# A change to a kernel

A Trainium2 kernel in Tile for eight cores. Each change is traced through the code before it is run; then its result is given, and at the end why.

## The inputs

From the reference program:

~~~python
kernel_name = 'mk_prb_d1_jaxref_r8_53a8ca'
_drawn_inputs = setup_float32
def setup_float32(seed: int=0):
    np.random.seed(seed)
    _w = jnp.asarray
    def _L0_attn_setup():
        import math
        import jax, jax.numpy as jnp
        import numpy as np
        B, T, C, H = (1, 512, 128, 16)
        HD = C // H
        def get_slopes(n):
            def pow2(n):
                start = 2 ** (-2 ** (-(math.log2(n) - 3)))
                return [start * start ** i for i in range(n)]
            if math.log2(n).is_integer():
                return pow2(n)
            cp2 = 2 ** math.floor(math.log2(n))
            return pow2(cp2) + get_slopes(2 * cp2)[0::2][:n - cp2]
        key = jax.random.key(0)
        ks = jax.random.split(key, 5)
        x = jax.random.normal(ks[0], (B, T, C), dtype=jnp.float32)
        mk = lambda k: 0.02 * jax.random.normal(k, (C, C), dtype=jnp.float32)
        return {'x': x, 'Wq': mk(ks[1]), 'bq': jnp.zeros((C,), jnp.float32), 'Wk': mk(ks[2]), 'bk': jnp.zeros((C,), jnp.float32), 'Wv': mk(ks[3]), 'bv': jnp.zeros((C,), jnp.float32), 'Wo': 0.02 / math.sqrt(24) * jax.random.normal(ks[4], (C, C), dtype=jnp.float32), 'bo': jnp.zeros((C,), jnp.float32)}
    _L0_attn_in = _L0_attn_setup()
    def _L0_ffn_setup():
        import jax, jax.numpy as jnp
        import numpy as np
        D_MODEL = 128
        HIDDEN = 512
        NUM_EXPERTS = 8
        TOP_K = 2
        DEPTH = 12
        DEPTH_SCALE = 1.0 / np.sqrt(DEPTH)
        key = jax.random.key(0)
        k_x, k_r, k_g, k_u, k_d = jax.random.split(key, 5)
        s_in = 1.0 / np.sqrt(D_MODEL)
        s_hid = 1.0 / np.sqrt(HIDDEN)
        return {'x': jax.random.normal(k_x, (2, 256, D_MODEL), dtype=jnp.float32), 'Wr': jax.random.normal(k_r, (D_MODEL, NUM_EXPERTS), dtype=jnp.float32) * s_in, 'Wg': jax.random.normal(k_g, (NUM_EXPERTS, D_MODEL, HIDDEN), dtype=jnp.float32) * s_in, 'Wu': jax.random.normal(k_u, (NUM_EXPERTS, D_MODEL, HIDDEN), dtype=jnp.float32) * s_in, 'Wd': jax.random.normal(k_d, (NUM_EXPERTS, HIDDEN, D_MODEL), dtype=jnp.float32) * s_hid}
    _L0_ffn_in = _L0_ffn_setup()
    _d = {'L0_attn_x': _L0_attn_in['x'], 'L0_attn_Wq': _L0_attn_in['Wq'], 'L0_attn_bq': _L0_attn_in['bq'], 'L0_attn_Wk': _L0_attn_in['Wk'], 'L0_attn_bk': _L0_attn_in['bk'], 'L0_attn_Wv': _L0_attn_in['Wv'], 'L0_attn_bv': _L0_attn_in['bv'], 'L0_attn_Wo': _L0_attn_in['Wo'], 'L0_attn_bo': _L0_attn_in['bo'], 'L0_ffn_Wr': _L0_ffn_in['Wr'], 'L0_ffn_Wg': _L0_ffn_in['Wg'], 'L0_ffn_Wu': _L0_ffn_in['Wu'], 'L0_ffn_Wd': _L0_ffn_in['Wd']}
    _x0 = _d['L0_attn_x']
    _d['L0_attn_x'] = jax.random.normal(jax.random.fold_in(jax.random.key(0), 1), (4, 1024, 128), dtype=_x0.dtype)
    del _x0
    return _d
def setup_float32(seed=0):
    import zlib
    import numpy as np
    out = dict(_drawn_inputs(seed))
    spreads = {'L0_attn_bq': (0.0, 0.8),
     'L0_attn_bk': (0.0, 0.8),
     'L0_attn_bv': (0.0, 0.8),
     'L0_attn_bo': (0.0, 0.1)}
    factors = {'L0_attn_Wq': 8.0, 'L0_attn_Wk': 8.0, 'L0_attn_Wv': 8.0, 'L0_attn_Wo': 8.0}
    for name, (base, spread) in spreads.items():
        noise = np.random.default_rng([zlib.crc32(name.encode()), seed]).standard_normal(out[name].shape)
        drawn = base * np.exp(spread * noise) if base else spread * noise
        out[name] = jnp.asarray(drawn.astype(out[name].dtype))
    for name, factor in factors.items():
        out[name] = (out[name] * factor).astype(out[name].dtype)
    return out
def setup_inputs():
    return {k: jnp.asarray(v).astype(jnp.bfloat16) for k, v in setup_float32(0).items()}
~~~

## The kernel

This version passes the check below.

~~~python
import contextlib
import math
import ml_dtypes
import numpy as np
import concourse.bass as bass
from concourse import mybir
BF = mybir.dt.bfloat16
F32 = mybir.dt.float32
U32 = mybir.dt.uint32
AF = mybir.ActivationFunctionType
ALU = mybir.AluOpType
AX = mybir.AxisListType
NH = 16
HD = 8
SC = 1.0 / math.sqrt(8.0)
CAP = 192
HC = CAP // 2
NBF = ml_dtypes.bfloat16
RMIN = 1e-30
RMAX = 1e25
BIG = 1e36
def input_shard_spec():
    return {"L0_attn_x": (("core_a", "core_b"), None, None)}
def _f32cols(a):
    a = np.ascontiguousarray(a.astype(np.float32))
    return a.view(np.uint16).view(NBF)
def _consts():
    slopes = np.array([2.0 ** (-0.5 * (i + 1)) for i in range(NH)], np.float64) * math.sqrt(8.0)
    s_hi = slopes.astype(NBF)
    s_mid = (slopes - s_hi.astype(np.float64)).astype(NBF)
    cc = np.zeros((4, 1024 + 512), NBF)
    k = np.arange(1024)
    q = 2 * np.arange(512)
    for o, v in ((0, k), (1024, q)):
        cc[0, o : o + len(v)] = 1.0
        cc[1, o : o + len(v)] = (v // 8) * 8 - 1024
        cc[2, o : o + len(v)] = v % 8 + 1
        cc[3, o : o + len(v)] = 1.0
    lw = np.zeros((3, 2, 2, 8, 16), NBF)
    for h in range(8):
        for g in range(2):
            a, b = s_hi[8 * g + h], s_mid[8 * g + h]
            lw[0, 1, g, h, 8:10] = 1.0
            lw[1, 1, g, h, 10:12] = 1.0
            lw[2, 1, g, h, 12:15] = 1.0
            lw[2, 0, g, h, 8:12] = np.array([a, b, a, b])
            lw[0:2, 0, g, h, 12] = -a
    lc = np.concatenate([lw.reshape(3, 512), cc[1:4]], axis=1)
    hx = np.zeros((128, 8, 128), NBF)
    for h in range(8):
        hx[16 * h : 16 * h + 16, h] = 1.0
    st = np.zeros((128, CAP + 256), NBF)
    st[:, 0:CAP] = np.arange(CAP)[None, :]
    o = CAP
    st[:, o : o + 128] = (np.arange(128)[:, None] < np.arange(128)[None, :]).astype(np.float32)
    st[:, o + 128 : o + 256] = 1.0
    s2 = np.zeros((128, 8 + 8 + 32), np.float32)
    s2[:, 0:8] = np.arange(8)[None, :]
    s2[:, 8:16] = np.arange(8)[None, :] * CAP
    s2[:, 16:24] = (256 * np.arange(4)[:, None] + np.arange(2)[None, :]).reshape(1, 8) + 2 * np.arange(128)[:, None]
    dyn = np.zeros((2, 128, 64 + 4), NBF)
    for hb in range(2):
        p = np.arange(128)[:, None]
        c = np.arange(64)[None, :]
        dyn[hb, :, 0:64] = np.where(p <= 2 * c + hb, 0.0, -1e30)
        dyn[hb, :, 64:68] = _f32cols(np.tile(np.array([[1.0 - hb, float(hb)]]), (128, 1)))
    fm = np.zeros((2, 128, 1792 + 960), NBF)
    p = np.arange(128)[:, None]
    for hb in range(2):
        fm[hb, :, 0:1792] = np.where(np.arange(1792)[None, :] - 768 <= 2 * p + hb, 0.0, -1e38)
        fm[hb, :, 1792:] = np.where(p <= 2 * (np.arange(960)[None, :] - 448) + hb, 0.0, -1e38)
    return lc, hx, np.eye(128).astype(NBF), st, s2, dyn, fm
def kernel(tc, ins, outs):
    nc = tc.nc
    x = ins["L0_attn_x"]
    out = outs[0]
    lc_np, hx_np, id_np, st_np, s2_np, dyn_np, fm_np = _consts()
    lc_d = nc.inline_tensor(lc_np, name="lc_const")
    hx_d = nc.inline_tensor(hx_np, name="hx_const")
    id_d = nc.inline_tensor(id_np, name="id_const")
    st_d = nc.inline_tensor(st_np, name="st_const")
    s2_d = nc.inline_tensor(s2_np, name="s2_const")
    dyn_d = nc.inline_tensor(dyn_np, name="dyn_const")
    fm_d = nc.inline_tensor(fm_np, name="fm_const")
    zdr = tc.dram_tile([1024, 128], BF, name="zdr")
    tdr = tc.dram_tile([8 * CAP, 1], U32, name="tdr")
    with (
        tc.sbuf_pool(name="cst", bufs=1) as cst,
        tc.sbuf_pool(name="wk", bufs=4) as wk,
        tc.psum_pool(name="ps", bufs=1) as ps,
    ):
        nc.scalar.preload_act_table_set("natural_log_exp_and_others")
        x_sb = cst.tile([128, 2, 4, 128], BF, name="x_sb")
        xv = x[0].rearrange("(a p i) c -> p a i c", a=2, i=4)
        nc.sync.dma_start(out=x_sb[:, 0], in_=xv[:, 0])
        warm = cst.tile([128, 512], BF, name="warm")
        wk_p = cst.tile([128, 2, 8, 16], BF, name="wk_p")
        wq_p = cst.tile([128, 2, 2, 8, 16], BF, name="wq_p")
        lc = cst.tile([4, 512 + 1536], BF, name="lc")
        lw = lc[:, 0:512].rearrange("o (n g h d) -> o n g h d", n=2, g=2, h=8)
        cc = lc[:, 512:2048]
        epsb = cst.tile([128, 1], F32, name="epsb")
        va = [cst.tile([128, 4, 16, 10], BF, name=f"va{a}") for a in range(2)]
        ph = [cst.tile([128, 16, 128], BF, name=f"ph{k}") for k in range(2)]
        nc.vector.memset(lc[0:1, 0:512], 0.0)
        nc.vector.memset(warm[:], 0.0)
        nc.vector.memset(lc[0:1, 512:2048].bitcast(U32), 0x3F803F80)
        nc.vector.memset(epsb[:], -0.5)
        eps5 = cst.tile([128, 1], F32, name="eps5")
        nc.vector.memset(eps5[:], 1e-5)
        nc.vector.memset(wk_p[:], 0.0)
        nc.vector.memset(wq_p[:], 0.0)
        wps = ps.tile([128, 512], F32, name="wps", tag="gu", bufs=4)
        def keep_warm(k):
            for _ in range(k):
                nc.tensor.matmul(wps[:], warm[:, 0:128], warm[:], start=True, stop=True)
        wqkv = cst.tile([128, 3, 128], BF, name="wqkv")
        ident_t = cst.tile([128, 128], BF, name="ident_t")
        ident = ident_t[:]
        hx = cst.tile([128, 8, 128], BF, name="hx")
        for n, k in enumerate(("bq", "bk")):
            nc.scalar.dma_start(out=lw[0:1, n, :, :, 0:8], in_=ins["L0_attn_" + k][:].rearrange("(o g h d) -> o g h d", o=1, g=2, h=8), allow_slow_non_contiguous=True)
        nc.sync.dma_start(out=lc[1:4], in_=lc_d[:, :])
        nc.gpsimd.dma_start(out=wqkv[:, 1, :], in_=ins["L0_attn_Wk"][:, :])
        pid = nc.gpsimd.partition_id()
        dyn = cst.tile([128, 68], BF, name="dyn")
        nc.gpsimd.dma_start(out=dyn[:], in_=dyn_d[bass.ds(pid % 2, 1), :, :].rearrange("o p f -> p (o f)"))
        nc.sync.dma_start(out=ident, in_=id_d[:, :])
        nc.scalar.dma_start(out=x_sb[:, 1], in_=xv[:, 1])
        nc.sync.dma_start(out=wqkv[:, 0, :], in_=ins["L0_attn_Wq"][:, :])
        nc.sync.dma_start(out=hx[:], in_=hx_d[:, :, :])
        nc.sync.dma_start(out=wqkv[:, 2, :], in_=ins["L0_attn_Wv"][:, :])
        for a in range(2):
            nc.gpsimd.memset(va[a][:, :, :, 8:9], 1.0)
        for k in range(2):
            nc.gpsimd.memset(ph[k][:, :, 0:64], 0.0)
        cmask = dyn[:, 0:64]
        sel = dyn[:, 64:68].bitcast(F32)
        st = cst.tile([128, st_np.shape[1]], BF, name="st")
        nc.sync.dma_start(out=st[:], in_=st_d[:, :])
        iota = st[:, 0:CAP]
        tri = st[:, CAP : 128 + CAP]
        ones = st[:, 128 + CAP : 256 + CAP]
        one_row = st[0:1, 128 + CAP : 129 + CAP]
        wr = cst.tile([128, 8], BF, name="wr")
        nc.sync.dma_start(out=wr[:], in_=ins["L0_ffn_Wr"][:, :])
        s2 = cst.tile([128, s2_np.shape[1]], F32, name="s2")
        nc.sync.dma_start(out=s2[:], in_=s2_d[:, :])
        iota8 = s2[:, 0:8]
        ecap = s2[:, 8:16]
        row = cst.tile([128, 4, 2], U32, name="row")
        sidx0 = cst.tile([HC, 16], U32, name="sidx0")
        nc.gpsimd.memset(sidx0[:], 1024)
        wg = cst.tile([128, 8, 512], BF, name="wg")
        wu = cst.tile([128, 8, 512], BF, name="wu")
        wd = cst.tile([128, 8, 4, 128], BF, name="wd")
        bvr = cst.tile([1, 128], BF, name="bvr")
        nc.sync.dma_start(out=bvr[:], in_=ins["L0_attn_bv"][:].rearrange("(o c) -> o c", o=1))
        xq_res = cst.tile([128, 4, 128], BF, name="xq_res")
        x2 = x[0].rearrange("(t p two) c -> two p t c", two=2, p=128)
        wo = cst.tile([128, 128], BF, name="wo")
        bo = cst.tile([128, 128], BF, name="bo")
        gv = ins["L0_ffn_Wg"][:, :, :].rearrange("e p f -> p e f")
        uv = ins["L0_ffn_Wu"][:, :, :].rearrange("e p f -> p e f")
        dv = ins["L0_ffn_Wd"][:, :, :].rearrange("e (k p) c -> p e k c", p=128)
        for e in range(0, 8, 2):
            nc.sync.dma_start(out=wg[:, e : e + 2, :], in_=gv[:, e : e + 2, :])
            nc.sync.dma_start(out=wu[:, e : e + 2, :], in_=uv[:, e : e + 2, :])
            if e == 0:
                nc.sync.dma_start(out=wo[:], in_=ins["L0_attn_Wo"][:, :])
            for ee in (e, e + 1):
                nc.sync.dma_start(out=wd[:, ee], in_=dv[:, ee])
            if e == 0:
                nc.sync.dma_start(out=bo[:], in_=ins["L0_attn_bo"][:].rearrange("(o c) -> o c", o=1).broadcast_to([128, 128]))
        wr2 = cst.tile([128, 2, 8], BF, name="wr2")
        id2 = cst.tile([128, 2, 128], BF, name="id2")
        nc.sync.dma_start(out=zdr[:, :].rearrange("(p k) c -> p (k c)", p=128), in_=warm[:].rearrange("p (o c) -> p o c", o=1).broadcast_to([128, 2, 512]))
        nc.sync.dma_start(out=tdr[:, :].rearrange("(p q) o -> p (q o)", p=HC), in_=sidx0[:])
        stats = cst.tile([128, 8, 6], F32, name="stats")
        mv = [cst.tile([128, 4, 2], F32, name=f"mv{a}") for a in range(2)]
        rstd = [cst.tile([128, 4], F32, name=f"rstd{a}") for a in range(2)]
        lnv = [cst.tile([128, 4], F32, name=f"lnv{a}") for a in range(2)]
        xn = cst.tile([128, 8, 128], BF, name="xn")
        xT = [cst.tile([128, 512], BF, name=f"xT{a}") for a in range(2)]
        kT = [cst.tile([128, 2, 512], BF, name=f"kT{a}") for a in range(2)]
        qs = [cst.tile([128, 2, 256], BF, name=f"qs{a}") for a in range(2)]
        qpad = [[cst.tile([128, 8, 128], BF, name=f"qpad{g}_{t}") for t in range(4)] for g in range(2)]
        kps, qps, xps, vps = {}, {}, {}, {}
        def consts(a, parts="kq"):
            tg = dict(tag="s", bufs=3) if a == 0 else dict(tag="gu", bufs=4)
            if "k" in parts:
                kps[a] = [ps.tile([128, 512], F32, name="kp", **tg) for _ in range(2)]
            if "q" in parts:
                qps[a] = ps.tile([128, 2, 256], F32, name="qp", tag="gu", bufs=4)
            for g in range(2 if "k" in parts else 0):
                nc.tensor.matmul(kps[a][g][:], lw[:, 1, g].rearrange("o h d -> o (h d)"), cc[:, 512 * a : 512 * a + 512], start=True, stop=False, skip_group_check=True)
            for g in range(2 if "q" in parts else 0):
                nc.tensor.matmul(qps[a][:, g, :], lw[:, 0, g].rearrange("o h d -> o (h d)"), cc[:, 1024 + 256 * a : 1280 + 256 * a], start=(g == 0), stop=False, skip_group_check=True)
        def bn(a, lo, hi):
            for i in range(lo, hi):
                nc.vector.bn_stats(stats[:, 4 * a + i, :], x_sb[:, a, i, :])
        def aggr(a):
            for i in range(4):
                nc.vector.bn_aggr(mv[a][:, i, :], stats[:, 4 * a + i, :])
        def rs0():
            nc.scalar.activation(lnv[0][:], mv[0][:, :, 1], AF.Ln, bias=eps5[:])
            nc.scalar.activation(rstd[0][:], lnv[0][:], AF.Exp, scale=-0.5)
        def rs(a):
            nc.gpsimd.tensor_scalar_add(lnv[a][:], mv[a][:, :, 1], 1e-5)
            nc.gpsimd.tensor_tensor(rstd[a][:], lnv[a][:], epsb[:].broadcast_to([128, 4]), ALU.pow)
        def scale_x(a, eng):
            for i in range(4):
                eng.tensor_scalar(xn[:, 4 * a + i, :], x_sb[:, a, i, :], mv[a][:, i, 0:1], rstd[a][:, i : i + 1], ALU.subtract, ALU.mult)
        def flip(a):
            xps[a] = ps.tile([128, 4, 128], BF, name="xT_ps", tag="o" if a == 0 else "gu", bufs=1 if a == 0 else 4)
            for i in range(4):
                nc.tensor.transpose(xps[a][:, i, :], xn[:, 4 * a + i, :], ident)
        def flip2(a, cp):
            cp(xT[a][:].rearrange("c (p i) -> c i p", i=4), xps[a][:])
        def proj_k(a):
            for g in range(2):
                nc.tensor.matmul(kps[a][g][:], wk_p[:, g].rearrange("p h d -> p (h d)"), xT[a][:], start=False, stop=True, skip_group_check=True)
        def proj_q(a):
            ev = xT[a][:].rearrange("p (j two) -> p two j", two=2)
            for g in range(2):
                for par in range(2):
                    nc.tensor.matmul(qps[a][:, g, :], wq_p[:, par, g].rearrange("p h d -> p (h d)"), ev[:, par, :], start=False, stop=(par == 1), skip_group_check=True)
        def proj_v(a):
            vps[a] = ps.tile([128, 4, 128], F32, name="vp", tag="gu", bufs=4)
            for i in range(4):
                nc.tensor.matmul(vps[a][:, i, :], xT[a][:, 128 * i : 128 * i + 128], wqkv[:, 2, :], start=True, stop=True)
        def evac_k(a, g, cp):
            cp(kT[a][:, g, :], kps[a][g][:])
        def evac_q(a):
            nc.vector.tensor_copy(qs[a][:], qps[a][:])
        def evac_v(a):
            nc.scalar.copy(va[a][:, :, :, 0:8], vps[a][:].rearrange("p i (h d) -> p i h d", d=8))
        def pad(eng, g, t):
            q = qs[t // 2][:, g, 128 * (t % 2) : 128 * (t % 2) + 128]
            eng.tensor_tensor(qpad[g][t][:], q.rearrange("p (o q) -> p o q", o=1).broadcast_to([128, 8, 128]), hx[:], ALU.mult)
        bvc = cst.tile([128, 1], F32, name="bvc")
        resid = cst.tile([128, 4, 128], F32, name="resid")
        lg = cst.tile([128, 4, 8], F32, name="lg")
        mx = cst.tile([128, 4, 8], F32, name="mx")
        ix = cst.tile([128, 4, 8], U32, name="ix")
        ixf = cst.tile([128, 4, 2], F32, name="ixf")
        oh = cst.tile([128, 4, 2, 8], F32, name="oh")
        sm = cst.tile([128, 4, 8], BF, name="sm")
        posm = cst.tile([128, 4, 8], F32, name="posm")
        ww = cst.tile([128, 4, 2], F32, name="ww")
        mo = [None] * 4
        xn_own = cst.tile([128, 4, 128], BF, name="xn_own")
        pm = cst.tile([128, 8, 4, CAP], BF, name="pm")
        xg = cst.tile([128, 8, CAP], BF, name="xg")
        yg = cst.tile([128, 4, 2, 128], BF, name="yg")
        base = cst.tile([128, 4, 8], F32, name="base")
        slot = cst.tile([128, 4, 2], F32, name="slot")
        slidx = cst.tile([128, 4, 2], U32, name="slidx")
        sidx = cst.tile([HC, 8, 2], U32, name="sidx")
        def route1():
            lg_ps = ps.tile([128, 4, 8], F32, name="lg_ps", tag="gu", bufs=4)
            xo_ps = ps.tile([128, 4, 128], F32, name="xo_ps", tag="gu", bufs=4)
            for t in range(4):
                ev = xT[t // 2][:, 256 * (t % 2) : 256 * (t % 2) + 256].rearrange("p (j two) -> p two j", two=2)
                for par in range(2):
                    nc.tensor.matmul(lg_ps[:, t, :], ev[:, par, :], wr2[:, par, :], start=(par == 0), stop=(par == 1))
            for t in range(4):
                ev = xT[t // 2][:, 256 * (t % 2) : 256 * (t % 2) + 256].rearrange("p (j two) -> p two j", two=2)
                for par in range(2):
                    nc.tensor.matmul(xo_ps[:, t, :], ev[:, par, :], id2[:, par, :], start=(par == 0), stop=(par == 1))
            nc.vector.tensor_copy(lg[:], lg_ps[:])
            for t in range(4):
                nc.vector.max(mx[:, t, :], lg[:, t, :])
            for t in range(4):
                nc.vector.max_index(ix[:, t, :], mx[:, t, :], lg[:, t, :])
            nc.vector.tensor_copy(ixf[:], ix[:, :, 0:2])
            i8b = iota8.rearrange("p (a b e) -> p a b e", a=1, b=1).broadcast_to([128, 4, 2, 8])
            ixb = ixf[:].rearrange("p t (k o) -> p t k o", o=1).broadcast_to([128, 4, 2, 8])
            nc.vector.tensor_tensor(oh[:], i8b, ixb, ALU.is_equal)
            nc.vector.tensor_tensor(sm[:], oh[:, :, 0, :], oh[:, :, 1, :], ALU.add)
            nc.vector.tensor_copy(xn_own[:], xo_ps[:])
        def route2():
            cum = ps.tile([128, 4, 8], F32, name="cum", tag="gu", bufs=4)
            for t in range(4):
                nc.tensor.matmul(cum[:, t, :], tri, sm[:, t, :], start=True, stop=(t == 0))
                for t2 in range(t):
                    nc.tensor.matmul(cum[:, t, :], ones, sm[:, t2, :], start=False, stop=(t2 == t - 1))
            nc.vector.scalar_tensor_tensor(posm[:], sm[:], -1024.0, cum[:], ALU.mult, ALU.add)
            nc.vector.tensor_scalar_add(posm[:], posm[:], 1024.0)
            ecb = ecap.rearrange("p (a e) -> p a e", a=1).broadcast_to([128, 4, 8])
            nc.vector.tensor_tensor(base[:], cum[:], ecb, ALU.add)
        dl = cst.tile([128, 4], F32, name="dl")
        ex = cst.tile([128, 4], F32, name="ex")
        dn = cst.tile([128, 4], F32, name="dn")
        def route4():
            nc.vector.tensor_tensor(dl[:], mx[:, :, 1], mx[:, :, 0], ALU.subtract)
        def route5():
            nc.scalar.activation(ex[:], dl[:], AF.Exp)
        def route3():
            bb = base[:].rearrange("p t (k e) -> p t k e", k=1).broadcast_to([128, 4, 2, 8])
            nc.vector.tensor_tensor(oh[:], oh[:], bb, ALU.mult)
            nc.vector.tensor_reduce(slot[:], oh[:], AX.X, ALU.add)
            nc.vector.tensor_scalar_min(slot[:], slot[:], float(8 * CAP - 1))
            nc.vector.tensor_copy(slidx[:], slot[:])
            nc.vector.tensor_copy(row[:].rearrange("p t k -> p (t k)"), s2[:, 16:24])
        def invert():
            ws = []
            for t in range(4):
                for k in range(2):
                    i = nc.gpsimd.indirect_dma_start(out=tdr[:, :], out_offset=bass.IndirectOffsetOnAxis(ap=slidx[:, t, k : k + 1], axis=0), in_=row[:, t, k : k + 1], in_offset=None)
                    for prev in ws:
                        tc.declare_no_dep(i.ins, prev.ins, reason="every choice of a token has a slot of its own")
                    ws.append(i)
            i = nc.sync.dma_start(out=sidx[:].rearrange("p e j -> p (e j)"), in_=tdr[:, :].rearrange("(q p) o -> p (q o)", p=HC), allow_slow_non_contiguous=True)
            for prev in ws:
                tc.add_manual_dep(i.ins, prev.ins.name, mybir.DependencyInfo(mybir.DependencyClass.Sync, mybir.DependencyReason.DATA), reason="all slots")
        late = [
            lambda: check_route(),
            lambda: nc.vector.tensor_scalar_add(dn[:], ex[:], 1.0),
            lambda: nc.vector.reciprocal(dn[:], dn[:]),
            lambda: nc.vector.tensor_scalar_mul(ww[:, :, 0], dn[:], float(0.5 / math.sqrt(12.0))),
            lambda: nc.vector.tensor_tensor(ww[:, :, 1], ww[:, :, 0], ex[:], ALU.mult),
        ]
        def build(e, t):
            nc.vector.tensor_scalar(pm[:, e, t, :], iota, posm[:, t, e : e + 1], None, ALU.is_equal)
        gps, yps = {}, {}
        def gather(e):
            gp = ps.tile([128, 2 * CAP], F32, name="gp", tag="gu", bufs=4)
            for ee in range(2):
                for t in range(4):
                    nc.tensor.matmul(gp[:, CAP * ee : CAP * ee + CAP], xn_own[:, t, :], pm[:, e + ee, t, :], start=(t == 0), stop=(t == 3))
            gps[e] = gp
        def gather2(e):
            gp = gps.pop(e)
            nc.vector.tensor_copy(xg[:, e : e + 2, :], gp[:, 0 : 2 * CAP].rearrange("p (k f) -> p k f", k=2))
        hs, gus, sgs = {}, {}, {}
        def chunk_mm(e, m):
            gu = ps.tile([128, 2, CAP], F32, name="gu", tag="gu", bufs=4)
            nc.tensor.matmul(gu[:, 0, :], wg[:, e, 128 * m : 128 * m + 128], xg[:, e, :], start=True, stop=True)
            nc.tensor.matmul(gu[:, 1, :], wu[:, e, 128 * m : 128 * m + 128], xg[:, e, :], start=True, stop=True)
            gus[(e, m)] = gu
        def chunk_act(e, m):
            gu = gus.pop((e, m))
            th = wk.tile([128, CAP], BF, name="th", tag="th", bufs=4)
            nc.scalar.activation(th[:], gu[:, 0, :], AF.Tanh, scale=0.5)
            sg = wk.tile([128, CAP], BF, name="sg", tag="sg", bufs=4)
            nc.vector.scalar_tensor_tensor(sg[:], th[:], 1.0, gu[:, 0, :], ALU.add, ALU.mult)
            sgs[(e, m)] = (sg, gu)
        def chunk_mul(e, m):
            sg, gu = sgs.pop((e, m))
            hh = wk.tile([128, CAP], BF, name="hh", tag="hh", bufs=10)
            nc.vector.tensor_tensor(hh[:], sg[:], gu[:, 1, :], ALU.mult)
            hs[(e, m)] = hh
        def down(e):
            yp = ps.tile([HC, 2, 128], F32, name="yp", tag="gu", bufs=4)
            for j in range(2):
                for m in range(4):
                    nc.tensor.matmul(yp[:, j, :], hs[(e, m)][:, HC * j : HC * j + HC], wd[:, e, m, :], start=(m == 0), stop=(m == 3))
            yps[e] = yp
        def down2(e):
            yp = yps.pop(e)
            ys = wk.tile([HC, 2, 128], BF, name="ys", tag="ys", bufs=8)
            nc.vector.tensor_copy(ys[:], yp[:])
            for j in range(2):
                i = nc.gpsimd.indirect_dma_start(out=zdr[:, :], out_offset=bass.IndirectOffsetOnAxis(ap=sidx[:, e, j : j + 1], axis=0), in_=ys[:, j, :], in_offset=None, bounds_check=1023, oob_is_err=False)
                for prev in scat:
                    tc.declare_no_dep(i.ins, prev.ins, reason="every row has one expert slot")
                scat.append(i)
        scat = []
        order = [1, 0, 3, 2]
        last_t = order[-1]
        def fetch():
            i = nc.sync.dma_start(out=yg[:], in_=zdr[:, :].rearrange("(t p k) c -> p t (k c)", t=4, p=128).rearrange("p t (k c) -> p t k c", k=2))
            for prev in scat:
                tc.add_manual_dep(i.ins, prev.ins.name, mybir.DependencyInfo(mybir.DependencyClass.Sync, mybir.DependencyReason.DATA), reason="all rows")
        fs = {}
        evs = [cst.tile([128, 8, 128], BF, name=f"every{t}") for t in range(4)]
        fins = [cst.tile([128, 128], BF, name=f"fin{t}") for t in range(4)]
        ov = out.rearrange("b (t p two) c -> t p b (two c)", two=2, p=128)
        exch = {}
        coll = contextlib.ExitStack()
        def open_exchange():
            c = coll.enter_context(tc.collective(replica_groups=[list(range(8))], shared_outs=[ev[:] for ev in evs], sems=4))
            for t, sem in zip(order, c.sems):
                exch[t] = (c, sem)
        def store(t, ev, eng):
            return eng.dma_start(out=ov[t], in_=ev.rearrange("p (b two) c -> p b (two c)", two=2))
        def send(t):
            c, sem = exch[t]
            c.remote_dma_broadcast_einops(evs[t][:], fins[t][:], remote_sem=sem, repeat="R p f -> S p R f")
            if t == last_t:
                for q, eng in zip(order, (nc.scalar, nc.scalar, nc.scalar, nc.sync)):
                    receive(q, eng)
                coll.close()
        def receive(t, eng):
            c, sem = exch[t]
            c.wait_inc(sem, 16, acquire=[evs[t][:]])
            i = store(t, evs[t][:], eng)
            if t == order[2]:
                tc.add_manual_dep(i.ins, exch["fin"].ins.name, mybir.DependencyInfo(mybir.DependencyClass.Sync, mybir.DependencyReason.DATA), reason="after the last exchange")
        ul = []
        for t in order:
            us = [("d", 2 * t, g, hh) for g in range(2) for hh in range(2)] + [("h", 2 * t + 1, g, None) for g in range(2)]
            us += [("f", i, g, hh) for i in range(2 * t) for g in range(2) for hh in range(2)]
            for n, u in enumerate(us):
                ul.append((t, n == 0, n == len(us) - 1) + u)
        cm = cmask.rearrange("p (o c) -> p o c", o=1)
        st_s, st_p, st_o = {}, {}, {}
        def emit_s(n):
            t, first, last, kind, i, g, hh = ul[n]
            s = ps.tile([128, 512], F32, name="s", tag="s", bufs=3)
            st_s[n] = s
            kt = kT[i // 4][:, g, 128 * (i % 4) : 128 * (i % 4) + 128]
            if kind == "h":
                nc.tensor.matmul(s[:], kt, qpad[g][t][:, :, 64:128], start=True, stop=False)
                nc.tensor.matmul(s[:], ident, cm.broadcast_to([128, 8, 64]), start=False, stop=True)
            else:
                if kind == "d":
                    nc.tensor.matmul(s[:].rearrange("p (h q) -> p h q", h=4)[:, :, 0:64], ident, cm.broadcast_to([128, 4, 64]), start=True, stop=False, skip_group_check=True)
                nc.tensor.matmul(s[:], kt, qpad[g][t][:, 4 * hh : 4 * hh + 4, :], start=(kind == "f"), stop=True, skip_group_check=True)
        def emit_exp(n):
            t, first, last, kind, i, g, hh = ul[n]
            s = st_s.pop(n)
            if kind == "h":
                p = ph[(t + g) % 2] if False else ph[t % 2][:, 8 * g : 8 * g + 8, :]
                nc.scalar.activation(p[:, :, 64:128], s[:].rearrange("p (h q) -> p h q", h=8), AF.Exp, scale=SC)
            else:
                p = wk.tile([128, 4, 128], BF, name="p", tag="p", bufs=8)
                nc.scalar.activation(p[:], s[:].rearrange("p (h q) -> p h q", h=4), AF.Exp, scale=SC)
            st_p[n] = p
        def emit_pv(n):
            t, first, last, kind, i, g, hh = ul[n]
            if first:
                st_o[t] = ps.tile([128, 16, 9], F32, name="o", tag="o")
            o = st_o[t]
            p = st_p.pop(n)
            for h in range(8 if kind == "h" else 4):
                hd = 8 * g + h if kind == "h" else 8 * g + 4 * hh + h
                nc.tensor.matmul(o[:, hd, :], p[:, h, :], va[i // 4][:, i % 4, hd, 0:9], start=(first and h == 0), stop=True, skip_group_check=True)
        fin_q = []
        flags = cst.tile([128, 96], BF, name="flags")
        bad = cst.tile([128, 128], BF, name="bad")
        big = cst.tile([128, 128], BF, name="big")
        half = cst.tile([128, 16], BF, name="half")
        nc.gpsimd.memset(flags[:], 0.0)
        nc.gpsimd.memset(bad[:], 0.0)
        nc.gpsimd.memset(big[:], BIG)
        def check_route():
            nc.vector.scalar_tensor_tensor(flags[:, 64:96], posm[:].rearrange("p t e -> p (t e)"), CAP - 0.5, sm[:].rearrange("p t e -> p (t e)"), ALU.is_lt, ALU.not_equal)
        def check_sums(t, rec):
            r = rec[:].rearrange("p h o -> p (h o)")
            nc.vector.tensor_scalar(half[:], r, RMAX, 0.5, ALU.is_le, ALU.max)
            dst = bad[:, 0:16] if t == last_t else flags[:, 16 * t : 16 * t + 16]
            nc.vector.scalar_tensor_tensor(dst, r, RMIN, half[:], ALU.is_ge, ALU.not_equal)
        def fold():
            nc.vector.tensor_reduce(bad[:, 16:17], flags[:], AX.X, ALU.max)
        def finish(t):
            o = st_o.pop(t)
            rec = wk.tile([128, 16, 1], F32, name="rec", tag="rec", bufs=2)
            nc.vector.reciprocal(rec[:], o[:, :, 8:9])
            on = wk.tile([128, 16, 8], BF, name="on", tag="on", bufs=2)
            nc.vector.tensor_tensor(on[:], o[:, :, 0:8], rec[:].broadcast_to([128, 16, 8]), ALU.mult)
            check_sums(t, rec)
            box = {}
            def f1():
                oT_ps = ps.tile([128, 128], BF, name="oT_ps", tag="gu", bufs=4)
                nc.tensor.transpose(oT_ps[:], on[:].rearrange("p h d -> p (h d)"), ident)
                oT = wk.tile([128, 128], BF, name="oT", tag="oT", bufs=2)
                nc.vector.tensor_scalar_add(oT[:], oT_ps[:], bvc[:])
                box["oT"] = oT
            def f2():
                f_ps = ps.tile([128, 128], F32, name="f_ps", tag="gu", bufs=4)
                if t == last_t:
                    nc.tensor.matmul(f_ps[:], big[:], bad[:], start=True, stop=False)
                nc.tensor.matmul(f_ps[:], box["oT"][:], wo[:], start=(t != last_t), stop=True)
                if t != last_t:
                    fs[t] = cst.tile([128, 128], F32, name=f"fs{t}")
                    nc.vector.tensor_tensor(fs[t][:], f_ps[:], resid[:, t, :], ALU.add)
                else:
                    fs[t] = f_ps
            fin_q.extend([f1, f2])
            return f1, f2
        def combine():
            def first(t):
                mo[t] = cst.tile([128, 128], F32, name=f"mo{t}")
                base_t = fs[t][:] if t != last_t else resid[:, t, :]
                nc.vector.scalar_tensor_tensor(mo[t][:], yg[:, t, 0, :], ww[:, t, 0:1], base_t, ALU.mult, ALU.add)
            def second(t):
                nc.vector.scalar_tensor_tensor((fins if t != last_t else mo)[t][:], yg[:, t, 1, :], ww[:, t, 1:2], mo[t][:], ALU.mult, ALU.add)
                if t != last_t:
                    send(t)
            first(order[0])
            for q in range(4):
                if q < 3:
                    first(order[q + 1])
                second(order[q])
        n_units = len(ul)
        FIRST = 16
        slot_of = []
        for c in range(32):
            slot_of.append(FIRST + c)
        by_slot = {}
        def at(n, f):
            by_slot.setdefault(n, []).append(f)
        chunks = {}
        for c in range(32):
            chunks.setdefault(slot_of[c], []).append((c // 4, c % 4))
        for e in range(8):
            at(slot_of[4 * e + 3] + 3, lambda e=e: down(e))
            at(slot_of[4 * e + 3] + (3 if e == 7 else 4), lambda e=e: down2(e))
        m_end = slot_of[31] + 4
        at(m_end, fetch)
        for pr in range(1, 4):
            lo, hi = slot_of[8 * (pr - 1)], slot_of[8 * pr] - 3
            items = [(2 * pr + ee, t) for ee in range(2) for t in range(4)]
            if pr == 3:
                lo, hi = lo - 2, hi - 2
            for q, it in enumerate(items):
                at(lo + q * (hi - lo) // 8, lambda it=it: build(*it))
            at(slot_of[8 * pr] - 3, lambda pr=pr: gather(2 * pr))
            at(slot_of[8 * pr] - 2, lambda pr=pr: gather2(2 * pr))
        at(n_units - 14, open_exchange)
        at(n_units - 10, combine)
        at(n_units - 12, fold)
        def misc_pe():
            bvc_ps = ps.tile([128, 1], F32, name="bvc_ps", tag="gu", bufs=4)
            nc.tensor.matmul(bvc_ps[:], bvr[:], one_row, start=True, stop=True)
            nc.vector.tensor_copy(bvc[:], bvc_ps[:])
        at(5, lambda: [nc.gpsimd.tensor_tensor(resid[:, t, :], xq_res[:, t, :], bo[:], ALU.add) for t in range(4)])
        for t in range(0):
            nc.gpsimd.tensor_tensor(resid[:, t, :], xq_res[:, t, :], bo[:], ALU.add)
        act, dve = nc.scalar.copy, nc.vector.tensor_copy
        at(0, lambda: scale_x(1, nc.vector))
        at(1, lambda: flip(1))
        at(2, lambda: flip2(1, dve))
        at(3, route1)
        at(4, lambda: consts(1, "q"))
        at(5, lambda: proj_q(1))
        at(7, route2)
        at(12, lambda: [consts(1, "k"), proj_k(1)])
        for ee in range(2):
            for t in range(4):
                at(8 + (4 * ee + t) // 3, lambda ee=ee, t=t: build(ee, t))
        at(14, lambda: evac_k(1, 0, dve))
        at(15, lambda: evac_k(1, 1, dve))
        at(10, lambda: proj_v(1))
        at(9, lambda: evac_q(1))
        at(11, lambda: evac_v(1))
        at(12, lambda: gather(0))
        at(12, route4)
        at(13, lambda: gather2(0))
        for g in range(2):
            at(12, lambda g=g: pad(nc.gpsimd, g, 3))
            at(18, lambda g=g: pad(nc.gpsimd, g, 2))
        at(13, route5)
        at(13, route3)
        at(14, invert)
        at(15, misc_pe)
        for q, f in enumerate(late):
            at(30 + 2 * q, f)
        E = mybir.EngineType
        with tc.manual_schedule(engines={E.PE, E.Activation, E.DVE, E.Pool}):
            pvn = 0
            keep_warm(9)
            bn(0, 0, 4)
            aggr(0)
            rs0()
            nc.scalar.preload_act_table_set("exp_and_others")
            nc.vector.tensor_copy(wk_p[:, :, :, 0:8], wqkv[:, 1, :].rearrange("p (g h d) -> p g h d", g=2, h=8))
            scale_x(0, nc.vector)
            flip(0)
            flip2(0, act)
            consts(0)
            keep_warm(1)
            for par in range(2):
                nc.vector.tensor_scalar_mul(wq_p[:, par, :, :, 0:8], wqkv[:, 0, :].rearrange("p (g h d) -> p g h d", g=2, h=8), sel[:, par : par + 1])
            bn(1, 0, 4)
            aggr(1)
            for par in range(2):
                nc.gpsimd.tensor_scalar_mul(id2[:, par, :], ident, sel[:, par : par + 1])
            rs(1)
            proj_q(0)
            evac_q(0)
            proj_k(0)
            evac_k(0, 0, act)
            pad(nc.vector, 0, 1)
            evac_k(0, 1, act)
            pad(nc.vector, 1, 1)
            nc.gpsimd.dma_start(out=xq_res[:], in_=x2[bass.ds(pid % 2, 1)].rearrange("o p t c -> (o p) t c"))
            for par in range(2):
                nc.gpsimd.tensor_scalar_mul(wr2[:, par, :], wr[:], sel[:, par : par + 1])
            for g in range(2):
                pad(nc.gpsimd, g, 0)
            proj_v(0)
            evac_v(0)
            emit_s(0)
            emit_s(1)
            for n in range(n_units):
                if n + 2 < n_units:
                    emit_s(n + 2)
                while pvn <= n - 2 and not (ul[pvn][1] and pvn > 0 and pvn > n - 4):
                    emit_pv(pvn)
                    if ul[pvn][2]:
                        finish(ul[pvn][0])
                        for q in range(2):
                            at(n + 2 + 2 * q, lambda: fin_q.pop(0)())
                    pvn += 1
                for c in chunks.get(n, []):
                    chunk_mm(*c)
                emit_exp(n)
                for c in chunks.get(n - 1, []):
                    chunk_act(*c)
                for f in by_slot.get(n, []):
                    f()
                for c in chunks.get(n - 1, []):
                    chunk_mul(*c)
            while pvn < n_units:
                emit_pv(pvn)
                pvn += 1
            while fin_q:
                fin_q.pop(0)()
            finish(last_t)
            while fin_q:
                fin_q.pop(0)()
            exch["fin"] = nc.vector.tensor_tensor(fins[last_t][:], fs[last_t][:], mo[last_t][:], ALU.add)
        send(last_t)
        seen = cst.tile([1, 8, 17], F32, name="seen")
        nseen = cst.tile([1, 1], F32, name="nseen")
        redo = cst.tile([1, 1], U32, name="redo")
        nc.vector.tensor_scalar(seen[:], evs[last_t][0:1, :, 0:17], BIG / 10, None, ALU.is_lt)
        nc.vector.tensor_reduce(nseen[:], seen[:].rearrange("p r c -> p (r c)"), AX.X, ALU.min)
        nc.vector.tensor_scalar(redo[:], nseen[:], 0.5, None, ALU.is_lt)
        again = nc.values_load(redo[0:1, 0:1], min_val=0, max_val=1)
        with tc.If(again != 0, preferred_fallthrough_block=False):
            with tc.sbuf_pool(name="fb", bufs=1) as fb:
                fm = fb.tile([128, 1792 + 960], BF, name="fm")
                nc.gpsimd.dma_start(out=fm[:], in_=fm_d[bass.ds(pid % 2, 1), :, :].rearrange("o p f -> p (o f)"))
                qf = fb.tile([128, 2, 32, 128], BF, name="qf")
                kf = fb.tile([128, 2, 1024], BF, name="kf")
                vf = fb.tile([128, 8, 16, 9], BF, name="vf")
                for g in range(2):
                    for t in range(4):
                        nc.vector.tensor_copy(qf[:, g, 8 * t : 8 * t + 8, :], qpad[g][t][:])
                for a in range(2):
                    nc.vector.tensor_copy(kf[:, :, 512 * a : 512 * a + 512], kT[a][:])
                    nc.vector.tensor_copy(vf[:, 4 * a : 4 * a + 4, :, :], va[a][:, :, :, 0:9])
                rm = fb.tile([128, 2, 32], F32, name="rm")
                with tc.For_i(0, 32) as i:
                    for g in range(2):
                        sb = fb.tile([128, 1024], F32, name="sb", tag="sb", bufs=2)
                        for a in range(2):
                            s = ps.tile([128, 512], F32, name="s", tag="s", bufs=3)
                            nc.tensor.matmul(s[:], qf[:, g, bass.ds(i, 1), :].rearrange("p o q -> p (o q)"), kf[:, g, 512 * a : 512 * a + 512], start=True, stop=True)
                            nc.vector.tensor_tensor(sb[:, 512 * a : 512 * a + 512], s[:], fm[:, bass.ds((3 - i // 8) * 256 + 512 * a, 512)], ALU.add)
                        nc.vector.tensor_reduce(rm[:, g, bass.ds(i, 1)], sb[:], AX.X, ALU.max)
                for g in range(2):
                    for t in range(4):
                        rmt = rm[:, g, 8 * t : 8 * t + 8]
                        mm = fb.tile([128, 8, 16], BF, name="mm", tag="mm", bufs=2)
                        nc.vector.memset(mm[:], 0.0)
                        nc.vector.tensor_scalar_mul(mm[:, :, 13], rmt, -1.0)
                        nc.vector.scalar_tensor_tensor(mm[:, :, 14], rmt, -1.0, mm[:, :, 13], ALU.mult, ALU.subtract)
                        m_ps = ps.tile([128, 128], BF, name="m_ps", tag="gu", bufs=4)
                        nc.tensor.transpose(m_ps[:], mm[:].rearrange("p h d -> p (h d)"), ident)
                        mt = fb.tile([128, 128], BF, name="mt", tag="mt", bufs=2)
                        nc.vector.tensor_copy(mt[:], m_ps[:])
                        mh = fb.tile([128, 8, 128], BF, name="mh", tag="mh", bufs=2)
                        nc.vector.tensor_tensor(mh[:], mt[:].rearrange("p (o q) -> p o q", o=1).broadcast_to([128, 8, 128]), hx[:], ALU.mult)
                        qft = qf[:, g, 8 * t : 8 * t + 8, :]
                        nc.vector.tensor_tensor(qft, qft, mh[:], ALU.add)
                xqf = fb.tile([128, 512], BF, name="xqf")
                for a in range(2):
                    ev = xT[a][:].rearrange("p (j two) -> p two j", two=2)
                    xqa = xqf[:, 256 * a : 256 * a + 256]
                    nc.vector.tensor_scalar_mul(xqa, ev[:, 0, :], sel[:, 0:1])
                    nc.vector.scalar_tensor_tensor(xqa, ev[:, 1, :], sel[:, 1:2], xqa, ALU.mult, ALU.add)
                oh2 = fb.tile([128, 4, 2, 8], F32, name="oh2")
                cb = fb.tile([128, 4, 8], F32, name="cb")
                acc = fb.tile([128, 4, 128], F32, name="acc")
                nc.vector.tensor_tensor(oh2[:], iota8.rearrange("p (a b e) -> p a b e", a=1, b=1).broadcast_to([128, 4, 2, 8]), ixf[:].rearrange("p t (k o) -> p t k o", o=1).broadcast_to([128, 4, 2, 8]), ALU.is_equal)
                for t in range(4):
                    nc.vector.tensor_scalar_mul(cb[:, t, :], oh2[:, t, 0, :], ww[:, t, 0:1])
                    nc.vector.scalar_tensor_tensor(cb[:, t, :], oh2[:, t, 1, :], ww[:, t, 1:2], cb[:, t, :], ALU.mult, ALU.add)
                nc.vector.tensor_copy(acc[:], resid[:])
                with tc.For_i(0, 8) as e:
                    hd = []
                    for m in range(4):
                        gps2 = ps.tile([128, 512], F32, name="g2", tag="gu", bufs=4)
                        ups2 = ps.tile([128, 512], F32, name="u2", tag="gu", bufs=4)
                        nc.tensor.matmul(gps2[:], wg[:, bass.ds(e, 1), 128 * m : 128 * m + 128].rearrange("p o f -> p (o f)"), xqf[:], start=True, stop=True)
                        nc.tensor.matmul(ups2[:], wu[:, bass.ds(e, 1), 128 * m : 128 * m + 128].rearrange("p o f -> p (o f)"), xqf[:], start=True, stop=True)
                        th = fb.tile([128, 512], BF, name="th2", tag="th2", bufs=2)
                        nc.scalar.activation(th[:], gps2[:], AF.Tanh, scale=0.5)
                        nc.vector.scalar_tensor_tensor(th[:], th[:], 1.0, gps2[:], ALU.add, ALU.mult)
                        hh = fb.tile([128, 512], BF, name="hh2", tag="hh2", bufs=5)
                        nc.vector.tensor_tensor(hh[:], th[:], ups2[:], ALU.mult)
                        hd.append(hh)
                    y2 = ps.tile([128, 4, 128], F32, name="y2", tag="gu", bufs=4)
                    for t in range(4):
                        for m in range(4):
                            nc.tensor.matmul(y2[:, t, :], hd[m][:, 128 * t : 128 * t + 128], wd[:, bass.ds(e, 1), m, :].rearrange("p o c -> p (o c)"), start=(m == 0), stop=(m == 3))
                    for t in range(4):
                        nc.vector.scalar_tensor_tensor(acc[:, t, :], y2[:, t, :], cb[:, t, bass.ds(e, 1)], acc[:, t, :], ALU.mult, ALU.add)
                fo = fb.tile([128, 4, 128], BF, name="fo")
                oa = fb.tile([128, 4, 16, 9], F32, name="oa")
                nc.vector.memset(oa[:], 0.0)
                with tc.For_i(0, 32) as n:
                    o2 = ps.tile([128, 16, 9], F32, name="o2", tag="o")
                    for g in range(2):
                        for hh in range(2):
                            s = ps.tile([128, 512], F32, name="s", tag="s", bufs=3)
                            zm = fm[:, bass.ds((n // 8) * 128 + 2240 - (n % 8) * 64, 128)]
                            nc.tensor.matmul(s[:], ident, zm.rearrange("p (o q) -> p o q", o=1).broadcast_to([128, 4, 128]), start=True, stop=False)
                            nc.tensor.matmul(s[:], kf[:, g, bass.ds((n % 8) * 128, 128)], qf[:, g, bass.ds((n // 8) * 8 + 4 * hh, 4), :], start=False, stop=True)
                            p2 = fb.tile([128, 4, 128], BF, name="p2", tag="p2", bufs=2)
                            nc.scalar.activation(p2[:], s[:].rearrange("p (h q) -> p h q", h=4), AF.Exp, scale=SC)
                            for h in range(4):
                                hd = 8 * g + 4 * hh + h
                                nc.tensor.matmul(o2[:, hd, :], p2[:, h, :], vf[:, bass.ds(n % 8, 1), hd, :].rearrange("p o d -> p (o d)"), start=(hd == 0), stop=True, skip_group_check=True)
                    oat = oa[:, bass.ds(n // 8, 1), :, :].rearrange("p o h d -> p (o h) d")
                    nc.vector.tensor_tensor(oat, oat, o2[:], ALU.add)
                for t in range(4):
                    rec = fb.tile([128, 16, 1], F32, name="rec2", tag="rec2", bufs=2)
                    nc.vector.reciprocal(rec[:], oa[:, t, :, 8:9])
                    on = fb.tile([128, 16, 8], BF, name="on2", tag="on2", bufs=2)
                    nc.vector.tensor_tensor(on[:], oa[:, t, :, 0:8], rec[:].broadcast_to([128, 16, 8]), ALU.mult)
                    oT_ps = ps.tile([128, 128], BF, name="oT_ps2", tag="gu", bufs=4)
                    nc.tensor.transpose(oT_ps[:], on[:].rearrange("p h d -> p (h d)"), ident)
                    oT = fb.tile([128, 128], BF, name="oT2", tag="oT2", bufs=2)
                    nc.vector.tensor_scalar_add(oT[:], oT_ps[:], bvc[:])
                    f_ps = ps.tile([128, 128], F32, name="f_ps2", tag="gu", bufs=4)
                    nc.tensor.matmul(f_ps[:], oT[:], wo[:], start=True, stop=True)
                    nc.vector.tensor_tensor(fo[:, t, :], f_ps[:], acc[:, t, :], ALU.add)
                ef = fb.tile([128, 8, 512], BF, name="ef")
                with tc.collective(replica_groups=[list(range(8))], shared_outs=[ef[:]], sems=1) as c:
                    (recv,) = c.sems
                    c.remote_dma_broadcast_einops(ef[:], fo[:].rearrange("p t c -> p (t c)"), remote_sem=recv, repeat="R p f -> S p R f")
                    c.wait_inc(recv, 16, acquire=[ef[:]])
                for t in range(4):
                    ev = fb.tile([128, 8, 128], BF, name=f"ef{t}")
                    nc.vector.tensor_copy(ev[:], ef[:, :, 128 * t : 128 * t + 128])
                    nc.sync.dma_start(out=ov[t], in_=ev[:].rearrange("p (b two) c -> p b (two c)", two=2))
~~~

## The check

Each version is built for the chip and then run in the instruction-level simulator with its race detector on. The run must end, and the outputs must be finite and agree with the reference within bounds. A version can fail by a data race, a semaphore race, a deadlock, NaN or inf, wrong values, a read of memory that it has not written, or a refusal by the build. The simulator fills memory that was never written with NaN and refuses most reads of bytes that still belong to an earlier tile. Tile gives a tile its slot at its first write; tiles of one tag take their slots in the order in which the code first writes them, while other ready work may be reordered; a deadlock over slots is found when the kernel is built.

## Change 1, to the kernel above

~~~diff
--- before.py
+++ after.py
@@ -495,7 +495,7 @@
                     first(order[q + 1])
                 second(order[q])
         n_units = len(ul)
-        FIRST = 16
+        FIRST = 17
         slot_of = []
         for c in range(32):
             slot_of.append(FIRST + c)
@@ -537,25 +537,25 @@
         at(4, lambda: consts(1, "q"))
         at(5, lambda: proj_q(1))
         at(7, route2)
-        at(12, lambda: [consts(1, "k"), proj_k(1)])
+        at(15, lambda: [consts(1, "k"), proj_k(1)])
         for ee in range(2):
             for t in range(4):
                 at(8 + (4 * ee + t) // 3, lambda ee=ee, t=t: build(ee, t))
-        at(14, lambda: evac_k(1, 0, dve))
-        at(15, lambda: evac_k(1, 1, dve))
+        at(16, lambda: evac_k(1, 0, dve))
+        at(17, lambda: evac_k(1, 1, dve))
         at(10, lambda: proj_v(1))
         at(9, lambda: evac_q(1))
         at(11, lambda: evac_v(1))
-        at(12, lambda: gather(0))
+        at(14, lambda: gather(0))
         at(12, route4)
-        at(13, lambda: gather2(0))
+        at(15, lambda: gather2(0))
         for g in range(2):
             at(12, lambda g=g: pad(nc.gpsimd, g, 3))
             at(18, lambda g=g: pad(nc.gpsimd, g, 2))
         at(13, route5)
         at(13, route3)
         at(14, invert)
-        at(15, misc_pe)
+        at(11, misc_pe)
         for q, f in enumerate(late):
             at(30 + 2 * q, f)
         E = mybir.EngineType
~~~

### Trace

1. The diff, hunk by hunk.
- `FIRST` 16 to 17: chunk `c` runs at trip 17+c, so `down`, `down2`, `fetch`, the pair builds and the later gathers move one trip. PSUM tag "gu" (4 buffers) and SBUF tags "th", "sg", "hh", "ys" are touched.
- `consts(1,"k")`, `proj_k(1)` from 12 to 15: two "kp" tiles of tag "gu".
- `evac_k(1,0)` from 14 to 16 and `evac_k(1,1)` from 15 to 17: writes of `kT[1]`.
- `gather(0)` from 12 to 14 and `gather2(0)` from 13 to 15: one "gp" tile, `xg[:, 0:2]`.
- `misc_pe` from 15 to 11: "bvc_ps", `bvc`.
No shape, operand or engine changes.

2. Trip numbers. For each t there are 6+8t units. The order [1, 0, 3, 2] gives 14, 6, 30 and 22, so units 0–13, 14–19, 20–49 and 50–71; `n_units` is 72. Chunks occupy trips 17..48. `m_end` is 52, `open_exchange` is at 58, `fold` at 60 and `combine` at 62.

3. Is `kT[1]` written before its first reader? The first unit with i >= 4 is unit 20, `("d", 6, 0, 0)`, and `emit_s(20)` runs at n=18. The evacuations are at 16 and 17. `qpad[0][3]` is padded at 12 from `qs[1]`, evacuated at 9. Every reader of `kT[1]` follows its writers in the code, so Tile sees a read after a write and orders them. The fallback's reads come later still.

4. Is `xg[:, 0:2]` ready for chunk 0? `gather(0)` at 14 reads `xn_own` (trip 3) and `pm` of experts 0 and 1 (trips 8..10). `gather2(0)` is at 15 and `chunk_mm(0, 0)` at 17. For pair 1 the builds run at 17+q*5//8, that is 17..21; `gather(2)` is at 22, `gather2(2)` at 23 and chunk 8 at 25. Pair 2: builds 25..29, gather at 30. Pair 3: builds 31..35, gather at 38, chunk 24 at 41. All precede their use.

5. Does `misc_pe` at 11 read something unwritten? `bvr` and `one_row` (in `st`) are loaded by DMAs issued before the loop, and Tile waits on them. The first reader of `bvc` is `f1` of t=1. Unit 13 passes `emit_pv` at n=15, so `finish(1)` is there, `f1` at 17 and `f2` at 19. The write comes first.

6. Slots of "gu" up to trip 19. First writes in order: wps, qp, vp, xT_ps (1), lg_ps and xo_ps (3), qp (4, freed at 9), cum (7), vp (10, freed at 11), bvc_ps (11), gp (14, freed at 15), kp and kp (15, freed at 16 and 17), gu0 (17), oT_ps (17), gu1 (18), gu2 (19), f_ps (19). At gu0 only the second kp is certain to be live. In `by_slot[17]`, `evac_k(1, 1)` was registered before `f1`. gu0 is released by `chunk_mul` at 18. At f_ps only gu1 and gu2 are live. None of these waits on something later in its own engine's program.

7. Does the shift produce a new crowd near trip 23? Unit 14 is a first unit and is held until n=18; unit 19 passes at n=21, so `finish(0)` is there, `f1` at 23 and `f2` at 25. This timing does not depend on `FIRST`. With `FIRST = 17`, `down(0)` is at slot_of[3]+3 = 23, and `gather2(2)` is also at 23. Formerly `down(0)` was at 22, one trip ahead of `f1`.

8. The sequence at 22 and 23 on PE: gu5 (22), gp (22), gu6 (23), yp (23), oT_ps (23). On DVE at 23: the `scalar_tensor_tensor` of `chunk_act(2's successor)`, precisely `chunk_act(1, 1)` on gu5; then `gather2(2)` reading gp; then `f1`'s add reading oT_ps; then `chunk_mul(1, 1)`, gu5's last reader. yp is freed only by `down2(0)` at 24. Could oT_ps wait for ever? If it had to take gu5's slot, the transpose would need `chunk_mul`, which stands behind `f1`'s add on DVE: a cycle.

9. The test of that question. When oT_ps is first written, gu5, gu6 and yp may be live, three tiles. The fourth, gp, has its only reader in `gather2(2)`, registered in `by_slot[23]` at setup and hence before `f1`, which is appended during the loop. `gather2` needs only PE work of trip 22. Tile takes slots from a free pool, so gp's slot can serve oT_ps without gu5. Only a strict rotation would force gu5's slot, and the allocation described is from a free pool. The suspicion closes on that, with no slot to spare.

10. Could yp itself block? At yp, gu5, gp and gu6 are live; gu4 was freed by `chunk_mul` at the end of 22. yp's matmuls read hh of chunks 0..3, multiplied at 18..21. At 24 gu7 comes after oT_ps is freed and gu5 is freed at the end of 23. At 25 gu8 and f_ps find yp freed at 24 and gu6 freed at the end of 24. No cycle.

11. Other crowds: `gather` and `down` keep their distance from the chunks. `finish(3)` comes at n=51, with `f1` at 53 and `f2` at 55, past the last chunk; `down(7)` and `down2(7)` are at 51. "hh" keeps its phase relative to `down`, so the 10 buffers hold the same number live. Tags "s" and "o" are untouched.

12. The tail: `down2(7)` fills `scat` to 16 entries at 51 before `fetch` at 52 takes its dependencies. `combine` at 62 finds `fs` of tiles 1, 0 and 3, the last set at 55, and `ww` finished at 38. `sidx`, requested at 14, is read by the first scatter at 24; Tile orders that. `flags` are complete at 51, before `fold` at 60.

13. PSUM contents: `consts(1,"k")` starts each kp bank with `start=True` and `proj_k` adds with `start=False`. The Trainium skill's PSUM page says a start clears the whole bank's bits over the written quadrants; each kp fills its own bank, so no other group is disturbed. gp's two groups run one after the other in one bank, as the gather lines write them.

14. Weighing: values are unchanged because work only moves, and every moved read stays behind its writer. The riskiest new access is oT_ps at trip 23, where four tiles crowd "gu"; it is closed by `gather2(2)` standing before `f1` on DVE and by allocation from a free pool. A slot deadlock is the remaining risk. The forecast is a pass.

Verdict before the run: it passes the check (chance of passing: 72 in 100).

### Result

The version passed the check.

## Why change 1 passed

A near version read memory that it had not written, or went out of bounds:

~~~text
concourse.bass_interp.WorkerFailure: Worker process crashed during simulation: 1 (exit code 1), 2 (exit code 1), 3 (exit code 1), 4 (exit code 1), 5 (exit code 1), 6 (exit code 1), 7 (exit code 1), 8 (exit code 1)
Worker 1 raised RuntimeError: Attempt to read data for sbuf tensor bvc_209 (id: 57) accessed memory that's uninitialized
(The other workers' errors are in this exception's `raised`, and on stderr.)
~~~

From that version to this one:

~~~diff
--- before.py
+++ after.py
@@ -556,5 +556,5 @@
         at(13, route3)
         at(14, invert)
-        at(18, misc_pe)
+        at(11, misc_pe)
         for q, f in enumerate(late):
             at(30 + 2 * q, f)
~~~

The easiest place to break was the order of `bvc`'s writer and first reader. Units of tile 1 are 0 to 13. `emit_pv(13)` runs at n=15, so `finish(1)` queues `f1` for trip 17, where `nc.vector.tensor_scalar_add(oT[:], oT_ps[:], bvc[:])` reads `bvc`. Its only writer is `nc.vector.tensor_copy(bvc[:], bvc_ps[:])` in `misc_pe`. With `at(11, misc_pe)` the copy is issued six trips earlier on the same engine, and Tile orders the read after it.

The near version has `at(18, misc_pe)`: at trip 17 nothing has been written, so Tile has no earlier write to tie the read to. The message names `bvc_209` as "uninitialized", which fits `f1` of tile 1; it does not name the instruction, so that reader is likely rather than stated. The deciding rule comes from the code and the message: the writer must come before the reader in emission order. The starting kernel's `at(15, misc_pe)` also kept it.

The other moves hold: `kT[1]` is written at 16 and 17, and `emit_s(20)` first reads it at 18; `gather2(0)` at 15 precedes chunk 0 at 17. At trip 23, `gather2(2)` frees gp before `f1` needs a slot.

On a chip. No chip run of this version is shown, and a pass in the simulator leaves that open.

The trace in hindsight. The forecast was right. Step 5 decided it: it put the copy at 11 and `f1` at 17, the pair whose reversal the near version's message shows. Steps 8 to 10 recount correctly: gu5, gu6 and yp are live at trip 23 when oT_ps needs the fourth buffer. Step 9 rested on slots coming from a free pool; a strict rotation of four would have given oT_ps gu5's slot and closed a cycle, and the build's success settles that doubt for this program. The trace named no second fault.

To carry over. When a helper such as `misc_pe` moves between trips, compute the trip of the first read, including readers queued at run time by `finish`, and check that the writer is emitted before it. When chunks shift against `f1`, recount the live tiles of the shared PSUM tag.
